# A change to a kernel

A Trainium2 kernel in raw Bass. Each change is traced through the code before it is run; then its result is given, and at the end why.

## The inputs

From the reference program:

~~~python
kernel_name = 'mk_gnn_preln_d4_gnn_r8_9f9e7b'
~~~

The reference program's inputs, by name, type and shape:

~~~text
x: float32 [512, 512]
src: int32 [16384]
dst: int32 [16384]
L0_gnn_Wq: float32 [512, 512]
L0_gnn_bq: float32 [512]
L0_gnn_Wk: float32 [512, 512]
L0_gnn_bk: float32 [512]
L0_gnn_Wv: float32 [512, 512]
L0_gnn_bv: float32 [512]
L0_gnn_Wo: float32 [512, 512]
L0_gnn_bo: float32 [512]
L0_gnn_W1: float32 [512, 1024]
L0_gnn_b1: float32 [1024]
L0_gnn_W2: float32 [1024, 512]
L0_gnn_b2: float32 [512]
L0_gnn_g1: float32 [512]
L0_gnn_be1: float32 [512]
L0_gnn_g2: float32 [512]
L0_gnn_be2: float32 [512]
L1_gnn_wc: float32 [512, 512]
L1_gnn_wn: float32 [512, 512]
L1_gnn_bias: float32 [512]
L2_gnn_gate_W: float32 [512, 4]
L2_gnn_gate_b: float32 [4]
L2_gnn_Wl: float32 [4, 2, 512, 512]
L2_gnn_bl: float32 [4, 2, 512]
L2_gnn_Wr: float32 [4, 2, 512, 512]
L3_gnn_W: float32 [512, 512]
L3_gnn_b: float32 [512]
~~~

## The kernel

This version passes the check below. Parts that the changes do not touch are left out, as marked.

~~~python
from contextlib import ExitStack
import numpy as np
import concourse.bass as bass
from concourse import mybir
from concourse.alu_op_type import AluOpType as ALU
ACT = mybir.ActivationFunctionType
F32 = mybir.dt.float32
F32R = mybir.dt.float32r
F16 = mybir.dt.float16
BF16 = mybir.dt.bfloat16
I32 = mybir.dt.int32
AX_X = mybir.AxisListType.X
P = 128
EPS = 1e-5
TOP_K = 2
def build(nc, d, out):
    N, D = d["x"].shape
    E = d["src"].shape[0]
    NT = N // P
    DT = D // P
    FT = 2 * D // P
    CH = E // P
    HEADS = 8
    HD = D // HEADS
    PAIRS = HEADS // 2
    EXPERTS = d["L2_gnn_gate_W"].shape[1]
    SCALE = float(HD) ** -0.5
    HN = N // 2
    STEPS = 2 * NT
    DIRECT = 2
    HALF = N // 2
    DIGIT = 3
    ONE = 127 - 9
    UN = 8
    UW = 4
    ACT_CHUNKS = 4
    RING = 32
    SEGMENTS = CH // RING
    FAR = 2.0 ** 100
    W_SCALE = 2.0 ** (127 - ONE)
    assert N == D == 512 and NT == DT == 4 and HD == 64 and CH % RING == 0 and RING % UN == 0
    at = [-(-nc.sbuf_base // 32) * 32]
    def region(size):
        start = at[0]
        at[0] += size
        return start
    def place(name, shape, dt, offset):
        return nc.alloc_sbuf_tensor_at(name, shape, dt, offset=offset)
    MAT = NT * D * 4
    rW, rX, rH, rT, rCT, rQK, rVZ, rEP, rM = (region(k * MAT) for k in (6, 1, 1, 2, 2, 4, 4, 3, 1))
    rB, rBL, rS = region(4 * D * 4), region(2 * D * 4), region(2048 + 1280)
    stage = [place(f"w_stage{i}", [P, 4, D], F32, rW + i * MAT) for i in range(2)]
    w_hi = [place(f"w_hi{i}", [P, 4, D], F32R, rW + (2 + i) * MAT) for i in range(2)]
    w_lo = [place(f"w_lo{i}", [P, 4, D], F32R, rW + (4 + i) * MAT) for i in range(2)]
    x_sb = place("x_sb", [P, NT, D], F32, rX)
    h_sb = place("h_sb", [P, NT, D], F32, rH)
    w_q = place("w_q", [P, 4, D], F32, rW + 2 * MAT)
    w_k = place("w_k", [P, 4, D], F32, rW + 3 * MAT)
    w_o = place("w_o", [P, 4, D], F32, rW + 5 * MAT)
    w_v = place("w_v", [P, 4, D], F32, rT + MAT)
    T_sb = place("T_sb", [P, DT, N], F32, rT)
    att_sb = place("att_sb", [P, DT, N], F32, rT)
    T_hi = place("T_hi", [P, DT, N], F32R, rT)
    T_lo = place("T_lo", [P, DT, N], F32R, rT + MAT)
    ct_hi = place("ct_hi", [P, NT, N], F32R, rCT)
    ct_lo = place("ct_lo", [P, NT, N], F32R, rCT + MAT)
    loop_hi = place("loop_hi", [P, NT, N], F32R, rCT)
    loop_lo = place("loop_lo", [P, NT, N], F32, rCT + MAT)
    q_sb = place("q_sb", [P, PAIRS, N], F32, rQK)
    k_sb = place("k_sb", [P, PAIRS, N], F32, rQK + MAT)
    v_sb = place("v_sb", [P, NT, D], F32, rQK + 2 * MAT)
    half_sum = place("half_sum", [P, HEADS // 2, HN], F32, rQK + 3 * MAT)
    pair_sums = [place(f"pair_sum{i}", [P, HN, HEADS // 2], F32, rQK + 3 * MAT + (1 - i) * 4 * HN * 4) for i in range(2)]
    ff_hi = place("ff_hi", [P, FT, N], F32R, rQK)
# ... lines 75 to 79 left out
    E_BUFS = 4
# ... lines 81 to 100 left out
    edge_i = place("edge_i", [P, 2, CH], I32, rEP + MAT)
    edge_f = place("edge_f", [P, 2, CH], F32, rEP + MAT + 1024)
    part_no = place("part_no", [P, 2, CH], I32, rEP + MAT + 1024)
    inner = place("inner", [P, 2, CH], I32, rEP + MAT + 2048)
    edge_m = place("edge_m", [P, 2, CH], F32, rEP + MAT + 3072)
    edge_w = place("edge_w", [P, CH], F32, rEP + MAT + 4096)
    iota_n = place("iota_n", [P, N], F16, rEP + MAT + 4608)
    packed = place("packed", [P, HALF], I32, rEP + MAT + 5632)
    inner_dst = place("inner_dst", [P, CH], F16, rEP + MAT + 6656)
    checked = place("checked", [P, 2], F32, rEP + MAT + 7680)
    slow_flag = place("slow_flag", [P, 1], I32, rEP + MAT + 7712)
    distance = place("distance", [P, ACT_CHUNKS, P], F16, rEP + 2 * MAT)
    zeros = place("zeros", [P, N], F16, rEP)
    digits = place("digits", [P, NT, N], I32, rEP + 2 * MAT)
    row = [place(f"row{i}", [P, D], F32, rB + i * D * 4) for i in range(4)]
    row_bl = [place(f"row_bl{i}", [P, D], F32, rBL + i * D * 4) for i in range(2)]
    inv_in_row = place("inv_in_row", [P, N], F32, rS)
    rsum = place("rsum", [P, 2, HN], F32, rS)
    small = [rS + 2048]
    def little(name, shape, dt=F32):
        start = small[0]
        size = int(np.prod(shape[1:])) * (2 if dt == BF16 else 4)
        small[0] += -(-size // 32) * 32
        return place(name, shape, dt, start)
    qk_bias = little("qk_bias", [P, 2, DT])
# ... lines 126 to 154 left out
    ident = place("ident", [P, P], F32, region(P * 4))
# ... lines 156 to 160 left out
    assert at[0] <= nc.sbuf_usable_end, (at[0], nc.sbuf_usable_end)
    def matrix(a, rows=slice(0, D), cols=slice(0, D)):
        return a[rows, cols].rearrange("(t p) n -> p t n", p=P)
    w1, w2 = d["L0_gnn_W1"], d["L0_gnn_W2"]
# ... lines 165 to 167 left out
    FIRST_EXPERT = len(units)
# ... lines 169 to 173 left out
    W_LAST = len(units) - 1
# ... lines 175 to 180 left out
    def ln_no(k, t):
        return ln_order.index((k, t)) + 1
    out_order = [(k, t) for k in (LN0, LN3, LN4, LN5) for t in range(NT)]
    def ln_out_no(k, t):
        return out_order.index((k, t)) + 1
    T0, T1, T3, T4 = range(4)
    WHOLE = 1
    C_ROWS = (2, 3, 0, 1)
    def tr_no(k, t):
        return NT * k + t + 1
    def split_no(k, t):
        return NT * (k - T1) + t + 1
    ctx = ExitStack()
    with ctx:
        ps = ctx.enter_context(nc.psum_tensor("ps", [P, 8, 512], F32))
        def sem(name):
            return ctx.enter_context(nc.semaphore(name))
        x_in = [sem(f"x_in{t}") for t in range(NT)]
        edges_in = sem("edges_in")
        cols_in = sem("cols_in")
        row_in = [sem(f"row_in{i}") for i in range(4)]
        bl_in = [sem(f"bl_in{i}") for i in range(2)]
        stage_in = [sem(f"stage_in{i}") for i in range(2)]
        raw_in = {n: sem(f"w{n}_in") for n in "qkvo"}
        hi_made = sem("hi_made")
        lo_made = sem("lo_made")
        consts = sem("consts")
        neg_made = sem("neg_made")
        onehot = sem("onehot")
        onehot_act = sem("onehot_act")
        distance_made = sem("distance_made")
        onehot_used = sem("onehot_used")
        digits_made = sem("digits_made")
        ct_hi_made = sem("ct_hi_made")
        total_ask = sem("total_ask")
        total_done = sem("total_done")
        flag_made = sem("flag_made")
        all_onehot = sem("all_onehot")
        all_used = sem("all_used")
        all_copied = sem("all_copied")
        ct_ready = sem("ct_ready")
# ... lines 222 to 235 left out
        tr_hi = sem("tr_hi")
        tr_lo = sem("tr_lo")
        q_done, q_made = sem("q_done"), sem("q_made")
        k_done, k_made = sem("k_done"), sem("k_made")
        v_done, v_made = sem("v_done"), sem("v_made")
        ones_made = sem("ones_made")
        zero_made = sem("zero_made")
        diag_made = sem("diag_made")
        coarse_made, max_read = sem("coarse_made"), sem("max_read")
        score_done, max_done, centred = sem("score_done"), sem("max_done"), sem("centred")
        exp_done, prob_done = sem("exp_done"), sem("prob_done")
        pv_done = sem("pv_done")
        att_made = sem("att_made")
        bo_added, b2_added, be2_added, bias1_added = sem("bo_added"), sem("b2_added"), sem("be2_added"), [sem(f"bias1_added{t}") for t in range(NT)]
        wo_done = sem("wo_done")
        c_tr, c_hi_made, c_lo_tr, c_lo_made = sem("c_tr"), sem("c_hi_made"), sem("c_lo_tr"), sem("c_lo_made")
        ff_done, ff_hi_made, ff_lo_made = sem("ff_done"), sem("ff_hi_made"), sem("ff_lo_made")
        w2_half_done, w2_done = sem("w2_half_done"), sem("w2_done")
        y2_read = sem("y2_read")
        beta_done, beta_hi_made, beta_lo_made = sem("beta_done"), sem("beta_hi_made"), sem("beta_lo_made")
        alpha_done, alpha_added = sem("alpha_done"), sem("alpha_added")
        gamma_done, x2_made = sem("gamma_done"), sem("x2_made")
        deg_done, deg_made = sem("deg_done"), sem("deg_made")
        pow_ask, pow_made = sem("pow_ask"), sem("pow_made")
        hr_hi_made, hr_lo_made = sem("hr_hi_made"), sem("hr_lo_made")
# ... lines 261 to 284 left out
        def w_free(u, first):
            if u < 2:
                return first
            if u == WN:
                return pv_done, 2 * STEPS
            return w_spent[u - 4] if u == WN + 2 else w_spent[u - 2]
        def home(u):
            return 2 if u == WN else u % 2
        def k_bank(j):
            return (4, 5, 6, 0)[j]
        def v_bank(t):
            return (2, 3, 1, 0)[t]
        def f32(t):
            return t.bitcast(F32)
        SLOT_BANK = (4, 6, 2)
        def slot_bank(i, g):
            return SLOT_BANK[(2 * i + g) % 3]
        def score_of(i, h):
            half = h // 2 % 2
            return ps[:, slot_bank(i, h // 4) + h % 2, half * HN:(half + 1) * HN]
        def group_scores(i, g):
            bank = slot_bank(i, g)
            return ps[:, bank:bank + 2, :].rearrange("p b (w n) -> p w b n", w=2)
        def wo_bank(t):
            return (6, 7, 4, 5)[t]
        def last_bank(t, half):
            return 0 if half == 1 else 4 + t
        def attended():
            return ps[:, 0:2, :].rearrange("p b (w n) -> p (b w) n", w=2)
        def probabilities(engine, i, heads):
            e = e_bufs[i % E_BUFS][:, heads]
            return engine.tensor_tensor(e, e, rsum[:, i % 2:i % 2 + 1, :].to_broadcast(list(e.shape)), ALU.mult)
        @block.sync
        def _(sp):
            for t in range(NT):
                sp.dma_start(x_sb[:, t, :], d["x"][t * P:(t + 1) * P, :]).then_inc(x_in[t], 16)
            sp.dma_start(w_q[:], matrix(d["L0_gnn_Wq"])).then_inc(raw_in["q"], 16)
            row_free = {B3: (v_made, NT)}
            def load_row(i):
                name, slot = rows_in[i]
                if i in row_free:
                    sp.wait_ge(*row_free[i])
                sp.dma_start(row[slot][:], d[name].unsqueeze(0).to_broadcast([P, D])).then_inc(row_in[slot], 16)
            def load_bl(e):
                if e >= 2:
                    sp.wait_ge(own_made, NT * (e - 1))
                sp.dma_start(row_bl[e % 2][:], d["L2_gnn_bl"][e, 1].unsqueeze(0).to_broadcast([P, D]))\
                  .then_inc(bl_in[e % 2], 16)
            def load_columns():
                with nc.allow_non_contiguous_dma("small per-partition vectors"):
                    for dst, src in ((bq, d["L0_gnn_bq"].rearrange("(j p) -> p j", p=P)),
                                     (bk, d["L0_gnn_bk"].rearrange("(j p) -> p j", p=P)),
                                     (b1[:], d["L0_gnn_b1"].rearrange("(j p) -> p j", p=P)),
                                     (gate_w[:], d["L2_gnn_gate_W"].rearrange("(t p) e -> p t e", p=P)),
                                     (gate_b[:], d["L2_gnn_gate_b"].unsqueeze(0).to_broadcast([P, EXPERTS]))):
                        sp.dma_start(dst, src).then_inc(cols_in, 16)
                    for e in range(EXPERTS):
                        sp.dma_start(bl0[:, e, :], d["L2_gnn_bl"][e, 0].rearrange("(j p) -> p j", p=P))\
                           .then_inc(cols_in, 16)
            sp.dma_start(w_k[:], matrix(d["L0_gnn_Wk"])).then_inc(raw_in["k"], 16)
            load_columns()
            sp.dma_start(w_v[:], matrix(d["L0_gnn_Wv"])).then_inc(raw_in["v"], 16)
            for i in (BV, GAMMA1, BETA1):
                load_row(i)
            sp.dma_start(w_o[:], matrix(d["L0_gnn_Wo"])).then_inc(raw_in["o"], 16)
            ahead = {W1B: [GAMMA2], FIRST_EXPERT + 1: [B3]}
            for u, src in enumerate(units):
# ... lines 352 to 363 left out
            for half in range(2):
                sp.wait_ge(x4_made, NT + half)
                cols = slice(half * HN, (half + 1) * HN)
                sp.dma_start(out[(NT - 1) * P:NT * P, cols], x_sb[:, NT - 1, cols]).then_inc(stored, 16)
            sp.wait_ge(stored, 16 * (NT + 1))
        @block.gpsimd
        def _(gp):
            gp.memset(zeros[:], 0.0).then_inc(zero_made, 1)
            gp.iota(iota_n[:], pattern=[[1, N]], base=0, channel_multiplier=0,
                    allow_small_or_imprecise_dtypes=True).then_inc(consts, 1)
            gp.memset(ident[:], 0.0).then_inc(pool, 1)
            gp.memset(half_neg, -0.5).then_inc(consts, 1)
            gp.memset(one_col, 1.0).then_inc(consts, 1)
# ... lines 377 to 380 left out
            def split_lo(u):
                gp.wait_ge(hi_made, u + 1)
                gp.wait_ge(*w_free(u, (wo_done, NT)))
                s, h = u % 2, home(u)
                gp.tensor_tensor(w_lo[h][:, 0:2], stage[s][:, 0:2], f32(w_hi[h][:, 0:2]), ALU.subtract)
                gp.tensor_tensor(w_lo[h][:, 2:4], stage[s][:, 2:4], f32(w_hi[h][:, 2:4]), ALU.subtract)\
                  .then_inc(lo_made, 1)
            def split_lo_tile(u, k):
                if k == 0:
                    gp.wait_ge(hi_made, u + 1)
                s = u % 2
                ins = gp.tensor_tensor(w_lo[s][:, k], stage[s][:, k], f32(w_hi[s][:, k]), ALU.subtract)
                if k == DT - 1:
                    ins.then_inc(lo_made, 1)
            def add_bias1(t):
                gp.wait_ge(ln_out, ln_out_no(LN3, t))
                gp.dma_start(x_sb[:, t, :], d["L1_gnn_bias"].unsqueeze(0).to_broadcast([P, D]), accum_op=ALU.add)\
                  .then_inc(bias1_added[t], 16)
            def rstd_of(k):
                for t in range(NT):
                    power(ln_no(k, t))
            def power(n):
                gp.wait_ge(ln_var, n)
                gp.tensor_tensor(rstd[:, n - 1:n], vareps[:, n - 1:n], half_neg, ALU.pow).then_inc(ln_rstd, 1)
            def add_row(name, target, done):
                gp.dma_start(target[:], d[name].unsqueeze(0).unsqueeze(0).to_broadcast([P, NT, D]),
                             accum_op=ALU.add).then_inc(done, 16)
            for t in range(NT - 1):
                power(ln_no(LN0, t))
# ... lines 410 to 416 left out
            gp.tensor_scalar(edge_w[:].bitcast(I32), part_no[:, 1, :], DIGIT * 2.0 ** 23, ONE * 2.0 ** 23, ALU.mult,
                             ALU.add).then_inc(weight_made, 1)
            gp.wait_ge(total_ask, 1)
            for k in range(DT - 1):
                split_lo_tile(W1A, k)
            gp.wait_ge(sums_made, 1)
            split_lo_tile(W1A, DT - 1)
            gp.wait_ge(ln_out, ln_out_no(LN0, NT - 1))
            add_row("L0_gnn_be2", x_sb, be2_added)
            gp.wait_ge(tr_done, tr_no(T0, NT - 1))
            add_row("L0_gnn_bo", h_sb, bo_added)
            for i in range(1, STEPS):
                e, pairs = e_bufs[i % E_BUFS], pair_sums[i % 2]
                gp.wait_ge(sums_made, max(i - 1, 1))
                for g in range(2):
                    gp.wait_ge(exp_done, 2 * i + g + 1)
                    gp.tensor_tensor(pairs[:, :, 2 * g:2 * g + 2].rearrange("p n h -> p h n"), e[:, 4 * g:4 * g + 2],
                                     e[:, 4 * g + 2:4 * g + 4], ALU.add).then_inc(pairs_made, 1)
            rstd_of(LN1)
            gp.wait_ge(h_ready, NT)
            split_lo(W1B)
            gp.memset(ones[:], 1.0).then_inc(ones_made, 1)
            gp.wait_ge(pow_ask, 1)
            gp.tensor_tensor(isd[:], deg_1[:], half_neg.to_broadcast([P, NT]), ALU.pow).then_inc(pow_made, 1)
            gp.wait_ge(tr_done, tr_no(T1, NT - 1))
# ... lines 442 to 458 left out
        def _(act):
            def split_hi(u):
                act.wait_ge(stage_in[u % 2], 16 * (u // 2 + 1))
                act.wait_ge(*w_free(u, ((q_done, DT), (k_done, DT))[u % 2]))
                nc.scalar.activation(w_hi[home(u)][:], stage[u % 2][:], ACT.Copy).then_inc(hi_made, 1)
            def normalise(k, t, dst, src, func):
                n = ln_no(k, t)
                act.wait_ge(ln_scale, ln_out_no(k, t))
                nc.scalar.activation(dst[:, t, :], src[:, t, :], func, scale=rstd[:, n - 1:n],
                                     bias=shift[:, n - 1:n]).then_inc(ln_out, 1)
            def transposed_hi(k, bank, only=None):
                for t in range(NT) if only is None else [only]:
                    act.wait_ge(tr_done, tr_no(k, t))
                    place_of = wo_bank(t) if k == T1 else bank + t
                    nc.scalar.activation(T_hi[:, :, t * P:(t + 1) * P],
                                         ps[:, place_of, :].rearrange("p (k n) -> p k n", k=DT),
                                         ACT.Copy).then_inc(tr_hi, 1)
            act.dma_start(edge_i[:, 0, :], d["src"].rearrange("(p c) -> p c", p=P)).then_inc(edges_in, 16)
            act.dma_start(edge_i[:, 1, :], d["dst"].rearrange("(p c) -> p c", p=P)).then_inc(edges_in, 16)
# ... lines 478 to 492 left out
            def whole_T(t):
                act.wait_ge(tr_done, tr_no(T0, t))
                nc.scalar.activation(T_sb[:, :, t * P:(t + 1) * P], ps[:, t, :].rearrange("p (k n) -> p k n", k=DT),
                                     ACT.Copy).then_inc(T_made, 1)
            for t in range(NT - 1):
                normalise(LN0, t, h_sb, x_sb, ACT.Relu)
# ... lines 499 to 516 left out
                  .then_inc(k_made, 1)
            split_hi(W1A)
            act.wait_ge(digits_made, 1)
            nc.scalar.activation(ct_hi[:], digits[:], ACT.Copy, accum_out=checked[:, 0:1]).then_inc(ct_hi_made, 1)
            def exponentials(i):
                for g in range(2):
                    if i >= E_BUFS:
                        act.wait_ge(pv_done, 2 * (i - E_BUFS) + g + 1)
                    act.wait_ge(centred, 2 * i + g + 1)
                    heads = e_bufs[i % E_BUFS][:, g * HEADS // 2:(g + 1) * HEADS // 2]
                    nc.scalar.activation(heads.rearrange("p (w b) n -> p w b n", w=2), group_scores(i, g), ACT.Exp,
                                         scale=SCALE).then_inc(exp_done, 1)
            def attended_out(half):
                act.wait_ge(pv_done, 2 * NT * (half + 1))
                nc.scalar.activation(att_sb[:, :, half * HN:(half + 1) * HN], attended(), ACT.Copy)\
                  .then_inc(att_made, 1)
            def coarse_scores(i, g):
                act.wait_ge(score_done, 2 * i + g + 1)
                if i >= 1:
                    act.wait_ge(max_read, i)
                heads = s_bf[:, g * HEADS // 2:(g + 1) * HEADS // 2]
                nc.scalar.activation(heads.rearrange("p (w b) n -> p w b n", w=2), group_scores(i, g), ACT.Copy)\
                  .then_inc(coarse_made, 1)
            coarse_scores(0, 0)
            for i in range(STEPS):
                exponentials(i)
                if i == 0:
                    coarse_scores(1, 0)
                if DIRECT <= i + 1 < STEPS:
                    coarse_scores(i + 1, 1)
                if i == NT + 2:
                    attended_out(0)
                if i + 2 < STEPS:
                    coarse_scores(i + 2, 0)
            attended_out(1)
            for t in range(NT // 2):
                transposed_hi(T1, None, t)
            for n, s in enumerate(C_ROWS):
                act.wait_ge(c_tr, n + 1)
                nc.scalar.activation(c_hi[:, s, :], ps[:, s, :], ACT.Copy).then_inc(c_hi_made, 1)
            for t in range(NT // 2, NT):
                transposed_hi(T1, None, t)
            split_hi(W1B)
            for j in range(FT):
                if j == DT:
                    split_hi(W2A)
                act.wait_ge(ff_done, j + 1)
                nc.scalar.activation(ff_hi[:, j, :], ps[:, j, :], ACT.Relu, bias=b1[:, j:j + 1])\
# ... lines 565 to 567 left out
            for t in range(NT):
                normalise(LN3, t, h_sb, x_sb, ACT.Relu)
                if t == 0:
# ... lines 571 to 573 left out
                    act.wait_ge(deg_done, 1)
                    nc.scalar.activation(inv_in_row[:], ps[:, 6, :], ACT.Copy).then_inc(deg_made, 1)
                transposed_hi(T3, 4, t)
                if t == NT - 2:
                    split_hi(WC)
            for t in range(NT):
                act.wait_ge(beta_done, t + 1)
                nc.scalar.activation(R_hi[:, t, :], ps[:, t, :], ACT.Copy).then_inc(beta_hi_made, 1)
            split_hi(FIRST_EXPERT)
            split_hi(FIRST_EXPERT + 1)
            for t in range(NT):
                normalise(LN4, t, h_sb, x_sb, ACT.Relu)
                act.wait_ge(ln_out, ln_out_no(LN4, t))
                nc.scalar.activation(R4_hi[:, t, :], h_sb[:, t, :], ACT.Copy).then_inc(hr_hi_made, 1)
                if t >= 1:
                    transposed_hi(T4, 0, t - 1)
            transposed_hi(T4, 0, NT - 1)
            for j in range(DT):
                act.wait_ge(agg_sum, j + 1)
                nc.scalar.activation(agg_hi[:, j, :], tmp[:, j, :], ACT.Copy).then_inc(agg_hi_made, 1)
                if j == 0:
                    act.wait_ge(gate_rows_done, 1)
# ... lines 596 to 599 left out
            for e in range(EXPERTS):
# ... lines 601 to 607 left out
                for t in range(NT):
                    act.wait_ge(z_done, NT * e + t + 1)
                    nc.scalar.activation(z_hi[:, t, :], ps[:, 4 + t, :], ACT.Copy).then_inc(z_hi_made, 1)
                split_hi(u + 4)
                if e == 0:
                    nc.scalar.activation(loop_hi[:], f32(c_hi[:]), ACT.Copy).then_inc(loop_copied, 1)
                if e == EXPERTS - 1:
                    act.wait_ge(bl_in[e % 2], 16 * (e // 2 + 1))
                    for t in range(NT):
                        act.wait_ge(x3_made, NT * e)
                        nc.scalar.activation(part[:, t, :], row_bl[e % 2][:], ACT.Copy, scale=gate[:, t, e:e + 1])                          .then_inc(bl_gated, 1)
                    break
                for t in range(NT):
# ... lines 621 to 627 left out
            for t in range(NT):
                nc.scalar.activation(tmp[:, t, :], row[b3_slot][:], ACT.Copy, scale=reach[:, t:t + 1])                  .then_inc(bias_row_made, 1)
            for t in range(NT):
                normalise(LN5, t, h_sb, x_sb, ACT.Relu)
                if t >= WHOLE:
                    act.wait_ge(ln_out, ln_out_no(LN5, t))
                    nc.scalar.activation(R_hi[:, t, :], h_sb[:, t, :], ACT.Copy).then_inc(last_hi_made, 1)
            for j in range(DT):
                act.wait_ge(mix_done, j + 1)
                nc.scalar.activation(agg_hi[:, j, :], ps[:, j, :], ACT.Copy).then_inc(mix_hi_made, 1)
        @block.vector
        def _(v):
            order = [0]
            def link(ins):
                order[0] += 1
                ins.then_inc(dve, 1)
                v.wait_ge(dve, order[0])
            def norm_stats(k, t, src):
                n = ln_no(k, t)
                link(nc.vector.bn_stats(stats[:], src[:, t, :]))
                link(nc.vector.bn_aggr(moments[:, n - 1, :], stats[:]))
                nc.vector.tensor_scalar(vareps[:, n - 1:n], moments[:, n - 1, 1:2], EPS,
                                        deg_1[:, t:t + 1] if k == LN5 else None, ALU.add,
                                        ALU.mult if k == LN5 else ALU.bypass).then_inc(ln_var, 1)
            def norm_shift(k, t):
                n = ln_no(k, t)
                v.wait_ge(ln_rstd, n)
                nc.vector.scalar_tensor_tensor(shift[:, n - 1:n], moments[:, n - 1, 0:1], -1.0, rstd[:, n - 1:n],
                                               ALU.mult, ALU.mult).then_inc(ln_scale, 1)
            def norm_scaled(k, t, gain, goal, base):
                n = ln_no(k, t)
                link(nc.vector.scalar_tensor_tensor(h_sb[:, t, :], h_sb[:, t, :], moments[:, n - 1, 0:1], gain[:],
                                                    ALU.subtract, ALU.mult))
                v.wait_ge(ln_rstd, n)
                return nc.vector.scalar_tensor_tensor(goal, h_sb[:, t, :], rstd[:, n - 1:n], base, ALU.mult, ALU.add)
            def wait_row(i):
                slot = rows_in[i][1]
                v.wait_ge(row_in[slot], 16 * (1 + sum(s == slot for _, s in rows_in[:i])))
                return row[slot]
            def transposed_lo(k, bank, t):
                v.wait_ge(tr_hi, split_no(k, t))
                cols = slice(t * P, (t + 1) * P)
                place_of = wo_bank(t) if k == T1 else bank + t
                nc.vector.tensor_tensor(T_lo[:, :, cols], ps[:, place_of, :].rearrange("p (k n) -> p k n", k=DT),
                                        f32(T_hi[:, :, cols]), ALU.subtract).then_inc(tr_lo, 1)
            for t in range(NT - 1):
                v.wait_ge(x_in[t], 16)
# ... lines 675 to 739 left out
                def whole_one_hots(s, c):
                    nc.vector.tensor_scalar(all_dst[:, s, :], iota_n[:], edge_f[:, 1, bass.ds(c, 1)], None,
                                            ALU.is_equal)
                    nc.vector.tensor_scalar(all_src[:, s, :], iota_n[:], edge_f[:, 0, bass.ds(c, 1)], None,
                                            ALU.is_equal).then_inc(all_onehot, 1)
# ... lines 745 to 765 left out
            def values_in(t):
                v.wait_ge(v_done, t + 1)
                nc.vector.tensor_tensor(v_sb[:, t, :], ps[:, v_bank(t), :], bv_row[:], ALU.add).then_inc(v_made, 1)
# ... lines 769 to 801 left out
            def head_inverse(i):
                r = rsum[:, i % 2, :]
                v.wait_ge(sums_made, i + 1)
                nc.vector.reciprocal(r, r).then_inc(rinv_made, 1)
            def normalised(i):
                v.wait_ge(rinv_made, i + 1)
                if i < STEPS - 1:
                    probabilities(nc.vector, i, slice(0, HEADS)).then_inc(prob_done, 2)
                else:
                    probabilities(nc.vector, i, slice(0, HEADS // 2)).then_inc(prob_done, 1)
                    probabilities(nc.vector, i, slice(HEADS // 2, HEADS)).then_inc(prob_done, 1)
# ... lines 813 to 829 left out
            def h1_start(t):
                v.wait_ge(wo_done, t + 1)
                v.wait_ge(bo_added, 16)
                link(nc.vector.tensor_tensor(h_sb[:, t, :], ps[:, wo_bank(t), :], h_sb[:, t, :], ALU.add))
                norm_stats(LN1, t, h_sb)
            def h1_finish(t):
                norm_scaled(LN1, t, g1_row, h_sb[:, t, :], be1_row[:]).then_inc(h_ready, 1)
# ... lines 837 to 881 left out
            def x1_finish(t):
                v.wait_ge(be2_added, 16)
                link(norm_scaled(LN2, t, g2_row, x_sb[:, t, :], x_sb[:, t, :]))
                norm_stats(LN3, t, x_sb)
# ... lines 886 to 922 left out
            def row_lo(t):
                v.wait_ge(hr_hi_made, t + 1)
                nc.vector.tensor_tensor(R4_lo[:, t, :], h_sb[:, t, :], f32(R4_hi[:, t, :]), ALU.subtract)\
                  .then_inc(hr_lo_made, 1)
# ... lines 927 to 946 left out
            def over_experts(a):
                return a[:].unsqueeze(2).to_broadcast([P, NT, EXPERTS])
# ... lines 949 to 968 left out
            def near_part(e, t):
                v.wait_ge(bl_gated, t + 1)
                v.wait_ge(near_done, NT * e + t + 1)
                nc.vector.scalar_tensor_tensor(part[:, t, :], ps[:, t, :], inv_gate[:, t:t + 1], part[:, t, :],
                                               ALU.mult, ALU.add).then_inc(near_added, 1)
            def last_own(e, t):
                v.wait_ge(own_done, NT * e + t + 1)
                v.wait_ge(near_added, t + 1)
                nc.vector.scalar_tensor_tensor(part[:, t, :], ps[:, 4 + t, :], gate[:, t, e:e + 1], part[:, t, :],
                                               ALU.mult, ALU.add).then_inc(expert_sum, 1)
# ... lines 979 to 1042 left out
            def last_row_lo(t):
                v.wait_ge(last_hi_made, t - WHOLE + 1)
                nc.vector.tensor_tensor(R_lo[:, t, :], h_sb[:, t, :], f32(R_hi[:, t, :]), ALU.subtract)\
                  .then_inc(last_lo_made, 1)
# ... lines 1047 to 1057 left out
            def finish(n, t, cols=slice(0, D), half=None):
                v.wait_ge(last_done, n)
                v.wait_ge(bias_row_made, t + 1)
                nc.vector.scalar_tensor_tensor(tmp[:, t, cols], ps[:, last_bank(t, half), cols], isd[:, t:t + 1],
                                               tmp[:, t, cols], ALU.mult, ALU.add).then_inc(last_sum, 1)
                v.wait_ge(last_sum, n)
                v.wait_ge(nan_added, t + 1)
                nc.vector.scalar_tensor_tensor(x_sb[:, t, cols], tmp[:, t, cols], 0.0, x_sb[:, t, cols], ALU.max,
                                               ALU.add).then_inc(x4_made, 1)
# ... lines 1067 to 1071 left out
        def _(pe):
            def mm3(goal, a_hi, a_lo, b_hi, b_lo, start, stop, **kw):
                nc.tensor.matmul(goal, a_hi, b_hi, start=start, stop=False, **kw)
                nc.tensor.matmul(goal, a_hi, b_lo, start=False, stop=False, **kw)
                return nc.tensor.matmul(goal, a_lo, b_hi, start=False, stop=stop, **kw)
            def weights(u):
                pe.wait_ge(lo_made, u + 1)
                return w_hi[home(u)], w_lo[home(u)]
            def col(t):
                return slice(t * P, (t + 1) * P)
            def transposes(bank, t):
                for j in range(DT):
                    last = nc.tensor.transpose(ps[:, bank, col(j)], h_sb[:, t, col(j)], ident[:])
                last.then_inc(tr_done, 1)
            def rows_tile(bank, t, w, done):
                for k in range(DT):
                    last = mm3(ps[:, bank, :], T_hi[:, k, col(t)], T_lo[:, k, col(t)], w[0][:, k, :],
                               w[1][:, k, :], k == 0, k == DT - 1)
                last.then_inc(done, 1)
            def sums_over_edges(bank, counts_hi, counts_lo, r_hi, r_lo, ready, value, together, done):
                def products(k, t):
                    goal = ps[:, bank + t, :]
                    nc.tensor.matmul(goal, counts_hi[:, k, col(t)], r_hi[:, k, :], start=k == 0, stop=False)
                    return nc.tensor.matmul(goal, counts_hi[:, k, col(t)], r_lo[:, k, :], start=False,
                                            stop=k == NT - 1)
# ... lines 1097 to 1112 left out
            def count_groups(first, count):
                for g in range(first, first + count):
                    pe.wait_ge(onehot, g + 1)
                    pe.wait_ge(onehot_act, g + 2)
                    for s in range(g * UN % RING, g * UN % RING + UN):
                        last = nc.tensor.matmul(ps[:, 7, 0:HALF], one_dst[:, s, :], one_src[:, s, :],
                                                start=False, stop=False, skip_group_check=True)
                    last.then_inc(onehot_used, 1)
            def plain_rows_tile(bank, t, src, w, done, steps=(0, 1, 2, 3)):
                for k in steps:
                    last = nc.tensor.matmul(ps[:, bank, :], src[:, k, col(t)], w[:, k, :], start=k == 0,
                                            stop=k == DT - 1)
                if k == DT - 1:
                    last.then_inc(done, 1)
            def values_part(t, *steps):
                plain_rows_tile(v_bank(t), t, T_sb, w_v, v_done, steps)
            def plain_columns_tile(bank, j, w, done):
                for k in range(DT):
                    last = nc.tensor.matmul(ps[:, bank, :], w[:, k, col(j)], T_sb[:, k, :], start=k == 0,
                                            stop=k == DT - 1)
                last.then_inc(done, 1)
            def blank(count):
                for _ in range(count):
                    nc.tensor.matmul(ps[:, 7, :], zeros[:, 0:P], zeros[:], start=True, stop=False,
                                     skip_group_check=True)
# ... lines 1138 to 1144 left out
            pe.wait_ge(T_made, NT)
            pe.wait_ge(raw_in["q"], 16)
            groups = 0
            for j, ready in enumerate((1, 1, 2, 2)):
                plain_columns_tile(j, j, w_q, q_done)
                count_groups(groups, ready)
                groups += ready
            pe.wait_ge(raw_in["k"], 16)
            for j, ready in enumerate((2, 2, 3, 3)):
                if k_bank(j) == 0:
# ... lines 1155 to 1158 left out
            pe.wait_ge(q_made, PAIRS)
            pe.wait_ge(raw_in["v"], 16)
            values_part(0, 0, 1, 2, 3)
            values_part(1, 0)
            pe.wait_ge(total_ask, 1)
            nc.tensor.matmul(ps[0:1, 7, 0:1], checked[:, 0:1], one_col, start=True, stop=True).then_inc(total_done, 1)
            values_part(1, 1, 2)
            pe.wait_ge(flag_made, 1)
# ... lines 1167 to 1169 left out
                def count(slot, value, start):
                    pe.wait_ge(all_onehot, value)
                    for t in range(NT):
                        last = nc.tensor.matmul(ps[:, 4 + t, :], all_dst[:, slot, col(t)], all_src[:, slot, :],
                                                start=start, stop=False, skip_group_check=True)
                    last.then_inc(all_used, 1)
# ... lines 1176 to 1181 left out
            def twice(a):
                return a.unsqueeze(1).to_broadcast([P, 2, HN])
            def scores(i, g):
                mt, half, n = i % NT, i // NT, 2 * i + g
                if n == 0:
                    pe.wait_ge(neg_made, 2)
                elif n == 2:
                    pe.wait_ge(v_made, 2)
                elif n > 2:
                    pe.wait_ge(exp_done, n - 2)
                q = slice(half * HN, (half + 1) * HN)
                for b in range(2):
                    nc.tensor.matmul(ps[:, slot_bank(i, g) + b, :], neg_ident[:], twice(no_edge[:, mt, q]),
                                     start=True, stop=False, skip_group_check=True)
                for h in range(4 * g, 4 * g + 4):
                    rows, j = slice(HD * (h % 2), HD * (h % 2 + 1)), h // 2
                    last = nc.tensor.matmul(score_of(i, h), k_sb[rows, j, col(mt)], q_sb[rows, j, q], start=False,
                                            stop=False, skip_group_check=True)
                last.then_inc(score_done, 1)
            def centre(i, g):
                pe.wait_ge(max_done, i + 1)
                for b in range(2):
                    last = nc.tensor.matmul(ps[:, slot_bank(i, g) + b, :], neg_ident[:], twice(m_bf[:]), start=False,
                                            stop=True, skip_group_check=True)
                last.then_inc(centred, 1)
            def values(i, part_no):
                mt = i % NT
                if i == 0:
                    pe.wait_ge(v_made, NT)
                if i == NT:
                    pe.wait_ge(att_made, 1)
                pe.wait_ge(prob_done, 2 * i + part_no + 1)
                for h in range(4 * part_no, 4 * part_no + 4):
                    rows = slice(HD * (h % 2), HD * (h % 2 + 1))
                    goal = ps[rows, h // 4, (h // 2 % 2) * HN:(h // 2 % 2 + 1) * HN]
                    last = nc.tensor.matmul(goal, v_sb[:, mt, h * HD:(h + 1) * HD], e_bufs[i % E_BUFS][:, h, :],
                                            start=mt == 0 and h % 4 < 2, stop=mt == NT - 1 and h % 4 >= 2,
                                            skip_group_check=True)
                last.then_inc(pv_done, 1)
            scores(0, 0)
            scores(0, 1)
            values_part(1, 3)
            values_part(2, 0, 1)
            for i in range(STEPS):
                centre(i, 0)
                centre(i, 1)
                if i == 0:
                    scores(1, 0)
                if i == 1:
                    values_part(3, 1)
                if i >= 3:
                    values(i - 3, 0)
                if i + 1 < STEPS:
                    scores(i + 1, 1)
                if i >= 3:
                    values(i - 3, 1)
                if i + 2 < STEPS:
                    scores(i + 2, 0)
                if i == 0:
                    values_part(2, 2, 3)
                    values_part(3, 0)
                if i == 1:
                    values_part(3, 2, 3)
            values(STEPS - 3, 0)
            values(STEPS - 3, 1)
            pe.wait_ge(raw_in["o"], 16)
            plain_rows_tile(wo_bank(0), 0, att_sb, w_o, wo_done)
            plain_rows_tile(wo_bank(1), 1, att_sb, w_o, wo_done)
            values(STEPS - 2, 0)
            values(STEPS - 2, 1)
            def count_transposes(src, bank, s, done):
                for t in range(NT):
                    last = nc.tensor.transpose(ps[:, bank, col(t)], f32(src[:, t, col(s)]), ident[:])
                last.then_inc(done, 1)
            pe.wait_ge(exp_done, 2 * STEPS)
            values(STEPS - 1, 0)
            values(STEPS - 1, 1)
            for s in C_ROWS[:2]:
                count_transposes(ct_hi, s, s, c_tr)
            pe.wait_ge(att_made, 2)
            plain_rows_tile(wo_bank(2), 2, att_sb, w_o, wo_done)
            for t in range(NT // 2):
                pe.wait_ge(h_ready, t + 1)
                transposes(wo_bank(t), t)
            for s in C_ROWS[2:]:
                count_transposes(ct_hi, s, s, c_tr)
            plain_rows_tile(wo_bank(3), 3, att_sb, w_o, wo_done)
            pe.wait_ge(c_hi_made, NT)
            hi, lo = weights(W1A)
            for half in range(2):
                pe.wait_ge(tr_lo, split_no(T1, 2 * half + 1))
                n = slice(half * HN, (half + 1) * HN)
                for j in range(DT):
                    if half == 0 and j >= 2:
                        pe.wait_ge(h_ready, j + 1)
                        transposes(wo_bank(j), j)
                    for k in range(DT):
                        last = mm3(ps[:, j, n], hi[:, k, col(j)], lo[:, k, col(j)], T_hi[:, k, n], T_lo[:, k, n],
                                   half == 0 and k == 0, k == DT - 1, skip_group_check=True)
# ... lines 1281 to 1312 left out
            def reached(t, counts, k, **kw):
                return nc.tensor.matmul(ps[:, 7, 2 * t:2 * t + 2], counts[:, k, col(t)], isd_2[:, k, :], **kw)
# ... lines 1315 to 1317 left out
            with pe.If(slow > 0):
                for t in range(NT):
                    for k in range(NT):
                        reached(t, c_lo, k, start=False, stop=False, skip_group_check=True)
            reached(NT - 1, c_hi, NT - 1, start=False, stop=True, skip_group_check=True).then_inc(reach_done, 1)
            pe.wait_ge(diag_made, NT)
            pe.wait_ge(ones_made, 1)
# ... lines 1325 to 1427 left out
                def own_rows(bank):
                    hi, lo = weights(FIRST_EXPERT + 4 * e + 3)
                    for t in range(NT):
                        for k in range(DT):
                            last = mm3(ps[:, bank + t, :], hid_hi[:, k, col(t)], hid_lo[:, k, col(t)], hi[:, k, :],
                                       lo[:, k, :], k == 0, k == DT - 1)
                        last.then_inc(own_done, 1)
# ... lines 1435 to 1471 left out
            def last_rows(t, j, half=None):
                pe.wait_ge(mix_lo_made, j + 1)
                n = slice(0, D) if half is None else slice(half * HN, (half + 1) * HN)
                return mm3(ps[:, last_bank(t, half), n], agg_hi[:, j, col(t)], agg_lo[:, j, col(t)], hi[:, j, n],
                           lo[:, j, n], j == 0, j == DT - 1)
# ... lines 1477 to 1486 left out
_INS = ["x", "src", "dst",
# ... lines 1488 to 1491 left out
def kernel(**inputs):
# ... lines 1493 to 1496 left out
    for name in _INS:
        a = np.ascontiguousarray(inputs[name])
        arrays[f"in_{name}"] = a
        d[name] = nc.dram_tensor(f"in_{name}", a.shape, mybir.dt.from_np(a.dtype), kind="ExternalInput").ap()
    out = nc.dram_tensor("out", arrays["in_x"].shape, F32, kind="ExternalOutput").ap()
# ... lines 1502 to 1505 left out
~~~

## The check

Each version is built for the chip and then run in the instruction-level simulator with its race detector on. The run must end, and the outputs must be finite and agree with the reference within bounds. A version can fail by a data race, a semaphore race, a deadlock, NaN or inf, wrong values, a read of memory that it has not written, or a refusal by the build. The simulator fills memory that was never written with NaN and refuses most reads of bytes that still belong to an earlier tile. The race detector takes semaphore waits and drains, with what follows from them, as order. Queue order serves between TensorE's matmuls and transposes, except in the row-tile case below; on another engine it does not order a compute instruction's write after an earlier compute instruction's read, whatever the distance. It also counts as data races, when nothing orders them, two engines on one PSUM bank and 32-partition quadrant, reads included; two matmuls from different row tiles of one tiling mode into one bank and quadrant; and two Pool instructions in which different Q7 cores both read or both write the same 16 partitions, the cores being counted from each operand's start partition. A wait on an engine's compute instruction covers its earlier compute instructions. Most reads of SBUF or PSUM bytes last written under another tensor's name are refused, padding included.

## Change 1, to the kernel above

~~~diff
--- before.py
+++ after.py
@@ -57,9 +57,11 @@
     w_q = place("w_q", [P, 4, D], F32, rW + 2 * MAT)
     w_k = place("w_k", [P, 4, D], F32, rW + 3 * MAT)
     w_o = place("w_o", [P, 4, D], F32, rW + 5 * MAT)
+    wo_lo = place("wo_lo", [P, 4, D], F32R, rW + 5 * MAT)
+    wo_minus = place("wo_minus", [P, 4, D], F32R, rEP)
+    wo_hi = place("wo_hi", [P, 4, D], F32R, rEP + MAT)
     w_v = place("w_v", [P, 4, D], F32, rT + MAT)
     T_sb = place("T_sb", [P, DT, N], F32, rT)
-    att_sb = place("att_sb", [P, DT, N], F32, rT)
     T_hi = place("T_hi", [P, DT, N], F32R, rT)
     T_lo = place("T_lo", [P, DT, N], F32R, rT + MAT)
     ct_hi = place("ct_hi", [P, NT, N], F32R, rCT)
@@ -110,6 +112,7 @@
     checked = place("checked", [P, 2], F32, rEP + MAT + 7680)
     slow_flag = place("slow_flag", [P, 1], I32, rEP + MAT + 7712)
     distance = place("distance", [P, ACT_CHUNKS, P], F16, rEP + 2 * MAT)
+    minus = place("minus", [P, P], F32R, rEP + 2 * MAT)
     zeros = place("zeros", [P, N], F16, rEP)
     digits = place("digits", [P, NT, N], I32, rEP + 2 * MAT)
     row = [place(f"row{i}", [P, D], F32, rB + i * D * 4) for i in range(4)]
@@ -206,6 +209,7 @@
         lo_made = sem("lo_made")
         consts = sem("consts")
         neg_made = sem("neg_made")
+        minus_made = sem("minus_made")
         onehot = sem("onehot")
         onehot_act = sem("onehot_act")
         distance_made = sem("distance_made")
@@ -245,7 +249,8 @@
         score_done, max_done, centred = sem("score_done"), sem("max_done"), sem("centred")
         exp_done, prob_done = sem("exp_done"), sem("prob_done")
         pv_done = sem("pv_done")
-        att_made = sem("att_made")
+        att_made, att_left, att_lo_made = sem("att_made"), sem("att_left"), sem("att_lo_made")
+        wo_minus_made, wo_hi_made, wo_lo_made = sem("wo_minus_made"), sem("wo_hi_made"), sem("wo_lo_made")
         bo_added, b2_added, be2_added, bias1_added = sem("bo_added"), sem("b2_added"), sem("be2_added"), [sem(f"bias1_added{t}") for t in range(NT)]
         wo_done = sem("wo_done")
         c_tr, c_hi_made, c_lo_tr, c_lo_made = sem("c_tr"), sem("c_hi_made"), sem("c_lo_tr"), sem("c_lo_made")
@@ -426,6 +431,9 @@
             gp.wait_ge(tr_done, tr_no(T0, NT - 1))
             add_row("L0_gnn_bo", h_sb, bo_added)
             for i in range(1, STEPS):
+                if i == 3:
+                    gp.wait_ge(wo_minus_made, DT)
+                    gp.dma_start(w_o[:], f32(wo_minus[:]), accum_op=ALU.add).then_inc(wo_lo_made, 16)
                 e, pairs = e_bufs[i % E_BUFS], pair_sums[i % 2]
                 gp.wait_ge(sums_made, max(i - 1, 1))
                 for g in range(2):
@@ -526,10 +534,20 @@
                     heads = e_bufs[i % E_BUFS][:, g * HEADS // 2:(g + 1) * HEADS // 2]
                     nc.scalar.activation(heads.rearrange("p (w b) n -> p w b n", w=2), group_scores(i, g), ACT.Exp,
                                          scale=SCALE).then_inc(exp_done, 1)
+            def wo_negated(t):
+                act.wait_ge(raw_in["o"], 16)
+                nc.scalar.activation(wo_minus[:, t], w_o[:, t], ACT.Copy, scale=-1.0).then_inc(wo_minus_made, 1)
+            def wo_rounded(t):
+                act.wait_ge(wo_minus_made, t + 1)
+                nc.scalar.activation(wo_hi[:, t], f32(wo_minus[:, t]), ACT.Copy, scale=-1.0).then_inc(wo_hi_made, 1)
             def attended_out(half):
+                cols = slice(half * HN, (half + 1) * HN)
                 act.wait_ge(pv_done, 2 * NT * (half + 1))
-                nc.scalar.activation(att_sb[:, :, half * HN:(half + 1) * HN], attended(), ACT.Copy)\
-                  .then_inc(att_made, 1)
+                nc.scalar.activation(T_hi[:, :, cols], attended(), ACT.Copy).then_inc(att_made, 1)
+            def attended_left(half):
+                cols = slice(half * HN, (half + 1) * HN)
+                act.wait_ge(att_left, half + 1)
+                nc.scalar.activation(T_lo[:, :, cols], attended(), ACT.Copy).then_inc(att_lo_made, 1)
             def coarse_scores(i, g):
                 act.wait_ge(score_done, 2 * i + g + 1)
                 if i >= 1:
@@ -538,6 +556,8 @@
                 nc.scalar.activation(heads.rearrange("p (w b) n -> p w b n", w=2), group_scores(i, g), ACT.Copy)\
                   .then_inc(coarse_made, 1)
             coarse_scores(0, 0)
+            act.wait_ge(ct_ready, 1)
+            nc.scalar.activation(minus[:], ident[:], ACT.Copy, scale=-1.0).then_inc(minus_made, 1)
             for i in range(STEPS):
                 exponentials(i)
                 if i == 0:
@@ -546,9 +566,16 @@
                     coarse_scores(i + 1, 1)
                 if i == NT + 2:
                     attended_out(0)
+                    attended_left(0)
                 if i + 2 < STEPS:
                     coarse_scores(i + 2, 0)
+                if i < 2:
+                    wo_negated(2 * i)
+                    wo_negated(2 * i + 1)
+                elif i < 2 + DT:
+                    wo_rounded(i - 2)
             attended_out(1)
+            attended_left(1)
             for t in range(NT // 2):
                 transposed_hi(T1, None, t)
             for n, s in enumerate(C_ROWS):
@@ -1209,7 +1236,7 @@
                 if i == 0:
                     pe.wait_ge(v_made, NT)
                 if i == NT:
-                    pe.wait_ge(att_made, 1)
+                    pe.wait_ge(att_lo_made, 1)
                 pe.wait_ge(prob_done, 2 * i + part_no + 1)
                 for h in range(4 * part_no, 4 * part_no + 4):
                     rows = slice(HD * (h % 2), HD * (h % 2 + 1))
@@ -1218,6 +1245,22 @@
                                             start=mt == 0 and h % 4 < 2, stop=mt == NT - 1 and h % 4 >= 2,
                                             skip_group_check=True)
                 last.then_inc(pv_done, 1)
+            def attended_without_high(half):
+                pe.wait_ge(minus_made, 1)
+                pe.wait_ge(att_made, half + 1)
+                for b in range(2):
+                    last = nc.tensor.matmul(ps[:, b, :], minus[:], T_hi[:, 2 * b:2 * b + 2, half * HN:(half + 1) * HN],
+                                            start=False, stop=True, skip_group_check=True)
+                last.then_inc(att_left, 1)
+            def wo_rows(t):
+                bank = ps[:, wo_bank(t), :]
+                for k in range(DT):
+                    nc.tensor.matmul(bank, T_hi[:, k, col(t)], wo_hi[:, k, :], start=k == 0, stop=False)
+                    nc.tensor.matmul(bank, T_hi[:, k, col(t)], wo_lo[:, k, :], start=False, stop=False)
+                pe.wait_ge(att_lo_made, t // 2 + 1)
+                for k in range(DT):
+                    last = nc.tensor.matmul(bank, T_lo[:, k, col(t)], wo_hi[:, k, :], start=False, stop=k == DT - 1)
+                last.then_inc(wo_done, 1)
             scores(0, 0)
             scores(0, 1)
             values_part(1, 3)
@@ -1235,6 +1278,8 @@
                     scores(i + 1, 1)
                 if i >= 3:
                     values(i - 3, 1)
+                if i == NT + 2:
+                    attended_without_high(0)
                 if i + 2 < STEPS:
                     scores(i + 2, 0)
                 if i == 0:
@@ -1244,9 +1289,11 @@
                     values_part(3, 2, 3)
             values(STEPS - 3, 0)
             values(STEPS - 3, 1)
-            pe.wait_ge(raw_in["o"], 16)
-            plain_rows_tile(wo_bank(0), 0, att_sb, w_o, wo_done)
-            plain_rows_tile(wo_bank(1), 1, att_sb, w_o, wo_done)
+            pe.wait_ge(wo_hi_made, DT)
+            pe.wait_ge(wo_lo_made, 16)
+            pe.wait_ge(exp_done, 2 * STEPS - 2)
+            wo_rows(0)
+            wo_rows(1)
             values(STEPS - 2, 0)
             values(STEPS - 2, 1)
             def count_transposes(src, bank, s, done):
@@ -1258,14 +1305,14 @@
             values(STEPS - 1, 1)
             for s in C_ROWS[:2]:
                 count_transposes(ct_hi, s, s, c_tr)
-            pe.wait_ge(att_made, 2)
-            plain_rows_tile(wo_bank(2), 2, att_sb, w_o, wo_done)
+            attended_without_high(1)
+            wo_rows(2)
             for t in range(NT // 2):
                 pe.wait_ge(h_ready, t + 1)
                 transposes(wo_bank(t), t)
             for s in C_ROWS[2:]:
                 count_transposes(ct_hi, s, s, c_tr)
-            plain_rows_tile(wo_bank(3), 3, att_sb, w_o, wo_done)
+            wo_rows(3)
             pe.wait_ge(c_hi_made, NT)
             hi, lo = weights(W1A)
             for half in range(2):
~~~

### Trace

1. The diff, in its order.
- SBUF: adds `wo_lo` (F32R, `rW + 5 * MAT`, the same bytes as `w_o`), `wo_minus` (F32R, `rEP`) and `wo_hi` (F32R, `rEP + MAT`). Removes `att_sb`. Adds `minus` (F32R, 512 bytes per partition, `rEP + 2 * MAT`).
- Semaphores: adds `minus_made`, `att_left`, `att_lo_made`, `wo_minus_made`, `wo_hi_made`, `wo_lo_made`.
- Pool: at i == 3, an accumulating DMA adds `wo_minus` into `w_o`.
- ACT: `wo_negated`, `wo_rounded`, `attended_out` now into `T_hi`, `attended_left` into `T_lo`, a write of `minus` after `ct_ready`, and their calls in the STEPS loop.
- PE: `values` at i == NT waits on `att_lo_made`. Adds `attended_without_high` (banks 0 and 1) and `wo_rows` (banks 6, 7, 4, 5). Removes the `raw_in["o"]` wait and puts in waits on `wo_hi_made`, `wo_lo_made` and `exp_done` 14.

2. Space. All new tensors lie inside regions that `region` already reserves, with MAT = 4*512*4 = 8192 bytes. The total does not grow.

3. Are the Wo values right? `wo_negated(t)` writes `wo_minus = -round(w_o)` with an F32R output. `wo_rounded(t)` writes `wo_hi = -wo_minus`, which is round(w_o). The DMA leaves w_o - round(w_o) in `w_o`. The arithmetic gives the low part.

4. Is the accumulating DMA legal and ordered? It is issued from `gp`, and the Trainium skill states that accumulation is SWDGE only. Source is `f32(wo_minus[:])` and destination is F32, so there is no cast. `gp.wait_ge(wo_minus_made, DT)` waits for 4, and ACT makes the increments at i = 0 (t = 0, 1) and i = 1 (t = 2, 3). Those same instructions read `w_o`, so the read-before-overwrite is ordered. ACT itself waited on `raw_in["o"]` 16, so the load has landed. The DMA only reads `wo_minus`, as `wo_rounded` does. PE waits on `wo_lo_made` 16, the full increment. The order is complete.

5. Under which name are the bytes of `wo_lo` written? The readers are `nc.tensor.matmul(bank, T_hi[:, k, col(t)], wo_lo[:, k, :], start=False, stop=False)`, four per tile. `wo_lo` is its own tensor: `wo_lo = place("wo_lo", [P, 4, D], F32R, rW + 5 * MAT)`.
The bytes at `rW + 5 * MAT` are written first by SP through `w_o` and then by Pool through `w_o`: `gp.dma_start(w_o[:], f32(wo_minus[:]), accum_op=ALU.add)`. The diff has no write through `wo_lo`. The third name on those bytes is `w_lo[1]`, written by `split_lo(W1B)`, which waits on `(wo_done, NT)` and so runs after all of the wo rows.
Could an unprinted line write `wo_lo`? The name is new in this diff, so left-out lines unchanged by it cannot. At the first `wo_rows(0)`, k = 0, the second matmul therefore reads bytes last written under `w_o`, which the check refuses. This differs from `f32(w_hi[...])`, where `bitcast` makes a view of the one tensor. It does not depend on timing.

6. Do the other new names have writers? `wo_hi` is written by `wo_rounded(0..3)` at i = 2..5, and PE waits on `wo_hi_made` 4. `wo_minus` is written under its own name and read through its bitcast. `T_hi` is written by `attended_out`, and `T_lo` by `attended_left`. `minus` is written under its own name behind `minus_made`. Each of these matches its reader's name.

7. Does the half-0 exchange deadlock? At PE i = 6, `values(3, 1)` brings `pv_done` to 8 and `scores(7, 1)` precedes it. ACT at i = 6 passes `exponentials(6)` (centred 14) and `coarse_scores(7, 1)` (score_done 16, already issued; the `max_read` 7 increment lies in the left-out maxima). `attended_out(0)` then sees `pv_done` 8 and increments `att_made`. PE multiplies and increments `att_left` to 1. ACT drains banks 0 and 1 and sets `att_lo_made` to 1. PE at i = 7 reaches `values(4, 0)` and waits for exactly that. The exchange progresses.

8. Does the residual accumulate? Banks 0 and 1 have written bits set by the values matmuls over both 64-row halves and all 512 columns. `start=False` adds -T_hi. For b = 0 the moving slice is T_hi pairs 0 and 1 and for b = 1 pairs 2 and 3, which matches `attended()`'s "(b w)" order. 256*2 = 512 columns fit one bank. The PE write and the ACT reads are separated by `att_made` and `att_left`.

9. Are banks 6 and 7 free for `wo_rows(0)` and `wo_rows(1)`? scores(6, 1) has (12+1)%3 = 1, banks 6 and 7, and its exponentials give exp_done 14. scores(7, 0) uses 14%3 = 2, banks 2 and 3. scores(7, 1) uses 15%3 = 0, banks 4 and 5. The wait for 14 is exact. Tiles 2 and 3 use banks 4 and 5 after the wait for 16.

10. T overlays: `T_hi` covers `T_sb` and `T_lo` covers `w_v`. Their last readers are the value parts issued before i = 2 ends. `pv_done` 8 comes later on PE, and a wait on an engine's compute instruction covers its earlier compute instructions. Half 1 writes other columns than those `wo_rows(0)` and `wo_rows(1)` read.

11. Overlays in `rEP` (`zeros`, the one-hots, edge arrays, possibly `e_bufs`) cannot be closed fully, because some placements (the one-hots, `e_bufs`), some readers and the increment of `ct_ready` are left out. `minus` over `digits` is guarded by `ct_ready`, whose increment is unseen. No fault is claimed there.

12. Weighing. The read of `wo_lo` over bytes last written as `w_o` is certain on every schedule and comes at the first Wo tile, before any output is compared. A builder objection to F32R data made by a plain F32 DMA is possible, but nothing printed states such a check. The forecast is a refused read in the simulator, since the bytes still belong to another tensor.

Verdict before the run: it reads memory that it has not written, or goes out of bounds (chance of passing: 9 in 100).

### Result

The version read memory that it had not written, or went out of bounds.

~~~text
RuntimeError: Attempt to read data for sbuf tensor wo_lo_60 (id: 17) accessed memory that's potentially conflicting with
  - w_o_59 (line 48, 
~~~

## Trying a fix

Step 5 found this: wo_lo_60 is the tensor that wo_rows reads, and w_o_59 is the name under which Pool's accumulating DMA last wrote those bytes. The message is cut after line 48. A repair needs a write through wo_lo, ordered after that DMA and before PE.

~~~diff
--- before.py
+++ after.py
@@ -252,4 +252,5 @@
         att_made, att_left, att_lo_made = sem("att_made"), sem("att_left"), sem("att_lo_made")
         wo_minus_made, wo_hi_made, wo_lo_made = sem("wo_minus_made"), sem("wo_hi_made"), sem("wo_lo_made")
+        wo_lo_rounded = sem("wo_lo_rounded")
         bo_added, b2_added, be2_added, bias1_added = sem("bo_added"), sem("b2_added"), sem("be2_added"), [sem(f"bias1_added{t}") for t in range(NT)]
         wo_done = sem("wo_done")
@@ -541,4 +542,7 @@
                 act.wait_ge(wo_minus_made, t + 1)
                 nc.scalar.activation(wo_hi[:, t], f32(wo_minus[:, t]), ACT.Copy, scale=-1.0).then_inc(wo_hi_made, 1)
+            def wo_low_rounded():
+                act.wait_ge(wo_lo_made, 16)
+                nc.scalar.activation(wo_lo[:], w_o[:], ACT.Copy).then_inc(wo_lo_rounded, 1)
             def attended_out(half):
                 cols = slice(half * HN, (half + 1) * HN)
@@ -575,4 +579,6 @@
                 elif i < 2 + DT:
                     wo_rounded(i - 2)
+                elif i == 2 + DT:
+                    wo_low_rounded()
             attended_out(1)
             attended_left(1)
@@ -1291,5 +1297,5 @@
             values(STEPS - 3, 1)
             pe.wait_ge(wo_hi_made, DT)
-            pe.wait_ge(wo_lo_made, 16)
+            pe.wait_ge(wo_lo_rounded, 1)
             pe.wait_ge(exp_done, 2 * STEPS - 2)
             wo_rows(0)
~~~

ACT reads w_o after all 16 increments and writes the same elements in place as F32R through wo_lo, so name and dtype match the matmul. Pool issues the DMA at i == 3, which needs nothing from ACT after i == 6, so no cycle appears. One semaphore is added and no space. The remaining risk is an overlay in rEP with left-out readers, such as zeros or the edge arrays, which the first fault could have hidden. Chance of passing: 66 in 100.

The patched version passed the check.

The run confirms that a write through `wo_lo` after Pool's DMA is enough; the patched version was not run on a chip. The patch only quiets the check: it keeps the accumulating DMA and the overlay at `rW + 5 * MAT`, and the ACT pass writes the same low part over itself, rounded to F32R, under the name that PE reads. Nothing shown says that a chip needs this pass. "A repair needs a write through wo_lo" is too strong: reading `w_o` itself as F32, with `T_hi` through `f32`, is another place to mend, untested.

## Why change 1 failed

The rule is the check's own: most reads of bytes last written under another tensor's name are refused, this matmul's among them, whatever the order. Before the change, the Wo tiles read `w_o`, the same name through which SP had loaded it.

On a chip the old bytes would hold the low part. PE waits for `wo_lo_made` 16, and the Trainium skill's DMA page says that the full increment means all data has landed. So only the checker objects.

The trace in hindsight. The forecast was right, by the right cause, and step 5 decided it. Recounted and found to hold: `pv_done` 8 after `values(3, 1)`, `centred` 14, `score_done` 16, and banks 6 and 7 for scores(6, 1) with `exp_done` 14. Step 7 leaned on the left-out maxima and step 11 on left-out placements and the increment of `ct_ready`. The patched version keeps `wo_minus`, `wo_hi` and `minus` where the change put them, and the exchange on banks 0 and 1, so its pass settles those doubts for the check. Step 12's doubt about a builder objection is not settled by that pass, since ACT there rewrites the data as F32R. The failing version does answer it: each version is built before it is run, and this one got as far as a refused read. The trace named no second fault, and the pass showed none.

To carry over. When two tensor names cover the same bytes, as here where the result of an in-place sum is read under a second name, check that the last write before each read goes through that name or a bitcast of it, even where semaphores order everything.
